# A change to a kernel

A Trainium2 kernel in Tile for eight cores. Each change is traced through the code before it is run; then its result is given, and at the end why.

## The inputs

From the reference program:

~~~python
kernel_name = 'mk_sandwich_d1_jaxref_r8_f4ca7e'
~~~

The reference program's inputs, by name, type and shape, before any split over the cores:

~~~text
L0_attn_x: bfloat16 [8, 512, 128]
L0_attn_w_q: bfloat16 [16, 64, 128]
L0_attn_w_k: bfloat16 [16, 64, 128]
L0_attn_w_v: bfloat16 [16, 64, 128]
L0_attn_w_o: bfloat16 [1024, 128]
L0_ffn_wqkv: bfloat16 [2, 128, 1536]
L0_ffn_q_scale: bfloat16 [2, 64]
L0_ffn_k_scale: bfloat16 [2, 64]
L0_ffn_wo: bfloat16 [2, 512, 128]
L0_ffn_ln_g: bfloat16 [2, 128]
L0_ffn_ln_b: bfloat16 [2, 128]
L0_ffn_w1: bfloat16 [2, 128, 682]
L0_ffn_b1: bfloat16 [2, 682]
L0_ffn_w2: bfloat16 [2, 341, 128]
L0_ffn_b2: bfloat16 [2, 128]
~~~

## The kernel

This version passes the check below. Lines that stand in the diff are not repeated here, as marked.

~~~python
import math
import numpy as np
import ml_dtypes
import concourse.bass as bass
from concourse import mybir
BF = mybir.dt.bfloat16
F32 = mybir.dt.float32
AF = mybir.ActivationFunctionType
OP = mybir.AluOpType
AX = mybir.AxisListType
T = 512
HID = 341
SET_E = "natural_log_exp_and_others"
SET_G = "gelu_and_others"
def input_shard_spec():
    return {"L0_attn_x": (("core_a", "core_b", "hbm"), None, None)}
def _const_mats():
    eye = np.eye(128, dtype=np.float64)
    cen = eye - 1.0 / 128
    cl = cen.copy()
    cl[64:] = 0
    cu = cen.copy()
    cu[:64] = 0
    ones = np.full((128, 128), 1.0 / 128)
    brow = np.zeros((128, 128))
    brow[0] = 1
    brow[32] = 1
    blk = np.zeros((128, 2))
    blk[:64, 0] = 1
    blk[64:, 1] = 1
    key = np.arange(128)[:, None]
    q = np.arange(64)[None, :]
# ... lines 33 to 42 stand in the diff
    half = np.arange(0, dh, 2, dtype=np.float32)
    inv = (1.0 / 10000.0 ** (half / dh)).astype(np.float32)
    t = np.arange(T, dtype=np.float32)
    fr = t[:, None] * inv[None, :]
    fr = np.concatenate([fr, fr], axis=-1).astype(np.float64)
    base = ((half + 0.4 * dh) / (1.4 * dh)).astype(np.float64)
    power = (t.astype(np.float64) - T // 2) / 32.0
    sc = base[None, :] ** power[:, None]
    sc = np.concatenate([sc, sc], axis=-1)
    sgn = np.where(np.arange(dh) < 32, -1.0, 1.0)
    a = np.stack([np.cos(fr) * sc, np.cos(fr) / sc], axis=1)
    b = np.stack([np.sin(fr) * sc * sgn, np.sin(fr) / sc * sgn], axis=1)
    a = a.reshape(4, 128, 2, 64).transpose(1, 0, 2, 3).reshape(128, 512)
    b = b.reshape(4, 128, 2, 64).transpose(1, 0, 2, 3).reshape(128, 512)
    return np.concatenate([a, b], axis=1).astype(np.float32)
def kernel(tc, ins, outs):
    nc = tc.nc
    PS = bass.MemoryType.PSUM
    x = ins["L0_attn_x"]
    out = outs[0]
    ca, cb = _const_mats()
    ca_d = nc.inline_tensor(ca, name="const_a")
    cb_d = nc.inline_tensor(cb, name="const_b")
    rope_d = nc.inline_tensor(_rope_tables(), name="const_rope")
# ... lines 67 to 77 stand in the diff
            ld = nc.scalar.preload_act_table_set(table)
            for i in phase["insts"]:
                tc.add_manual_dep(ld.ins, i.ins.name, nosync, reason="table order")
            phase["load"], phase["insts"] = ld, []
        def act(o, i, f, **kw):
            r = nc.scalar.activation(o, i, f, **kw)
            if phase["load"] is not None:
                tc.add_manual_dep(r.ins, phase["load"].ins.name, nosync, reason="table order")
            phase["insts"].append(r)
            return r
        def M(name="psm"):
            return psM.tile([128, 512], F32, name=name, tag="M")
        xT = cst.tile([128, T], BF, name="xT")
        wT = [cst.tile([128, 1024], BF, name=f"w{i}T") for i in range(3)]
        cat = cst.tile([128, ca_d.shape[1]], BF, name="cat")
        cbt = cst.tile([128, cb_d.shape[1]], BF, name="cbt")
        rope = cst.tile([128, 2, 4, 2, 64], F32, name="rope")
        nc.scalar.dma_start(out=cat[:], in_=ca_d[:, :])
        nc.sync.dma_start_transpose(out=xT[:].unsqueeze(1), in_=x[0])
        for wt, nm in zip(wT, ("L0_attn_w_q", "L0_attn_w_k", "L0_attn_w_v")):
            nc.sync.dma_start_transpose(out=wt[:].unsqueeze(1), in_=ins[nm][:, :, :].flatten_outer_dims())
        new_phase(SET_E)
        eye = cat[:, 0:128]
        cen = cat[:, 128:256]
        ones = cat[:, 256:384]
        blk = cat[:, 384:386]
# ... lines 104 to 118 stand in the diff
        b1z = cst.tile([128, 2, 6, 128], BF, name="b1z")
        V1 = cst.tile([128, 4, 16, 65], BF, name="V1")
# ... lines 121 to 173 stand in the diff
        xn = cst.tile([128, T], BF, name="xn")
        QT = cst.tile([128, 8, T], BF, name="QT")
        KT = cst.tile([128, 8, T], BF, name="KT")
        OT = cst.tile([128, 8, T], BF, name="OT")
# ... lines 178 to 183 stand in the diff
            dps = M("xps")
# ... lines 185 to 257 stand in the diff
                    for j in range(2):
                        for par in range(2):
                            hl = 2 * j + par
                            nc.tensor.matmul(
                                O[:, hl * 65:hl * 65 + 65],
                                lhsT=P[:, par, bi, j, :],
                                rhs=V1[:, kb, 4 * qd + hl, :],
# ... lines 265 to 293 stand in the diff
                o = 32 * hf
                s2 = qk_s[:, l, :, 32 - o:64 - o].unsqueeze(1).to_broadcast([128, 4, 2, 32])
                nc.gpsimd.tensor_tensor(tabB[:, l, :, :, o:o + 32], rope[:, 1, :, :, o:o + 32], s2, OP.mult)
        def prep_ffn(l):
            if l == 0:
                nc.vector.tensor_copy(vecf[:], vecs[:])
            for ag in range(2):
                dst = w1g[:, l, 3 * ag:3 * ag + 3].rearrange("p a b -> p (a b)")[:, 0:HID]
                nc.gpsimd.tensor_scalar(dst, w1[:, l, ag * HID:(ag + 1) * HID], vecf[:, 0, l:l + 1], None, OP.mult)
                bps = M("b1ps")
                nc.tensor.matmul(bps[0:1, 0:HID], lhsT=vecs[:, 1, l:l + 1], rhs=w1[:, l, ag * HID:(ag + 1) * HID], start=True, stop=True)
                full = wk.tile([1, HID], F32, name="b1full")
                nc.vector.tensor_tensor(full[:], bps[0:1, 0:HID], b1r[:, l, ag * HID:(ag + 1) * HID], OP.add)
# ... lines 307 to 320 stand in the diff
            ap = M("aps")
            for p in range(8):
                nc.tensor.matmul(ap[:, :n], lhsT=wo1c[:, p, :], rhs=OT[:, p, cs], start=(p == 0), stop=(p == 7))
            rs = ln_rs(ap[:, :n], n)
# ... lines 325 to 421 stand in the diff
                p = M("gp")
                for ci in range(3):
                    s = slice(ci * 128, (ci + 1) * 128)
                    nc.tensor.matmul(p[:, s], lhsT=b1z[:, l, 3 * ag + ci], rhs=brow, start=True, stop=False)
                    nc.tensor.matmul(p[:, s], lhsT=w1g[:, l, 3 * ag + ci], rhs=hn[:], start=False, stop=True)
# ... lines 427 to 494 stand in the diff
~~~

## The check

Each version is built for the chip and then run in the instruction-level simulator with its race detector on. The run must end, and the outputs must be finite and agree with the reference within bounds. A version can fail by a data race, a semaphore race, a deadlock, NaN or inf, wrong values, a read of memory that it has not written, or a refusal by the build. The simulator fills memory that was never written with NaN and refuses most reads of bytes that still belong to an earlier tile. Tile gives a tile its slot at its first write; tiles of one tag take their slots in the order in which the code first writes them, while other ready work may be reordered; a deadlock over slots is found when the kernel is built. The race detector takes semaphore waits and drains, with what follows from them, as order. Queue order serves between TensorE's matmuls and transposes, except in the row-tile case below; on another engine it does not order a compute instruction's write after an earlier compute instruction's read, whatever the distance. It also counts as data races, when nothing orders them, two engines on one PSUM bank and 32-partition quadrant, reads included; two matmuls from different row tiles of one tiling mode into one bank and quadrant; and two Pool instructions in which different Q7 cores both read or both write the same 16 partitions, the cores being counted from each operand's start partition. A wait on an engine's compute instruction covers its earlier compute instructions. Most reads of SBUF or PSUM bytes last written under another tensor's name are refused, padding included.

## Change 1, to the kernel above

~~~diff
--- before.py
+++ after.py
@@ -33,10 +33,14 @@
     ok = (key - q >= 0) & (key - q <= 64)
     m = np.where(ok, 0.0, -1e30)
     m_first = np.where(ok & (key >= 64), 0.0, -1e30)
-    std = np.concatenate([m, m] * 2, axis=1)
-    first = np.concatenate([m_first, m] * 2, axis=1)
+    std = np.concatenate([m, m] * 4, axis=1)
+    first = np.concatenate([m_first, m] * 4, axis=1)
+    el = eye.copy()
+    el[64:] = 0
+    eu = eye.copy()
+    eu[:64] = 0
     a = np.concatenate([eye, cen, ones, blk], axis=1)
-    b = np.concatenate([cl, cu, brow, std, first], axis=1)
+    b = np.concatenate([cl, cu, brow, std, first, el, eu], axis=1)
     return a.astype(ml_dtypes.bfloat16), b.astype(ml_dtypes.bfloat16)
 def _rope_tables():
     dh = 64
@@ -67,11 +71,9 @@
     nosync = mybir.DependencyInfo(mybir.DependencyClass.NoSync, mybir.DependencyReason.DATA)
     with (
         tc.tile_pool(name="cst", bufs=1) as cst,
-        tc.tile_pool(name="wk", bufs=3) as wk,
+        tc.tile_pool(name="wk", bufs=4) as wk,
         tc.tile_pool(name="pp", bufs=6) as pp,
-        tc.tile_pool(name="psS", bufs=2, space=PS) as psS,
-        tc.tile_pool(name="psO", bufs=1, space=PS) as psO,
-        tc.tile_pool(name="psM", bufs=3, space=PS) as psM,
+        tc.tile_pool(name="psM", bufs=8, space=PS) as psM,
     ):
         phase = {"load": None, "insts": []}
         def new_phase(table):
@@ -104,15 +106,16 @@
         cen_l = cbt[:, 0:128]
         cen_u = cbt[:, 128:256]
         brow = cbt[:, 256:384]
-        m_std = cbt[:, 384:640]
-        m_first = cbt[:, 640:896]
+        m_std = cbt[:, 384:896]
+        m_first = cbt[:, 896:1408]
+        eye_l = cbt[:, 1408:1536]
+        eye_u = cbt[:, 1536:1664]
         wqkv = cst.tile([128, 2, 1536], BF, name="wqkv")
         qk_s = cst.tile([128, 2, 2, 64], BF, name="qk_s")
         wo1 = cst.tile([128, 8, 128], BF, name="wo1")
-        woz = cst.tile([128, 2, 2, 4, 128], BF, name="woz")
+        wo = cst.tile([128, 2, 4, 128], BF, name="wo")
         w1 = cst.tile([128, 2, 2 * HID], BF, name="w1")
-        w2z = cst.tile([128, 2, 2, 3, 128], BF, name="w2z")
-        w2f = cst.tile([128, 3, 128], BF, name="w2f")
+        w2 = cst.tile([128, 2, 3, 128], BF, name="w2")
         b1r = cst.tile([1, 2, 2 * HID], BF, name="b1r")
         vecs = cst.tile([128, 3, 2], BF, name="vecs")
         w1g = cst.tile([128, 2, 6, 128], BF, name="w1g")
@@ -121,53 +124,44 @@
         VO = cst.tile([128, 2, 4, 8, 65], BF, name="VO")
         VE = cst.tile([128, 2, 4, 8, 65], BF, name="VE")
         QK = cst.tile([128, 2, 8, 64 + T], BF, name="QK")
-        OTL = cst.tile([128, 2, 4, T + 2], BF, name="OTL")
-        UT = cst.tile([128, 2, 3, T + 2], BF, name="UT")
-        XS0 = cst.tile([128, T + 1], BF, name="XS0")
+        OTL = cst.tile([128, 2, 4, T], BF, name="OTL")
+        UT = cst.tile([128, 2, 3, T], BF, name="UT")
+        XS = [cst.tile([128, T + 1], BF, name=f"XS{i}") for i in range(4)]
         eps = cst.tile([128, 1], F32, name="eps")
         lnb = cst.tile([128, 1], F32, name="lnb")
         nc.vector.memset(eps[:], 1e-5)
+        mhalf = cst.tile([128, 2], F32, name="mhalf")
+        nc.vector.memset(mhalf[:], -0.5)
         nc.vector.memset(lnb[:], 0.5 * 17 * math.log(2.0))
         nc.gpsimd.memset(V1[:, :, :, 64:65], 1.0)
-        nc.gpsimd.memset(woz[:, :, 0, :, 64:128], 0.0)
-        nc.gpsimd.memset(woz[:, :, 1, :, 0:64], 0.0)
-        nc.gpsimd.memset(w2z[:], 0.0)
-        nc.gpsimd.memset(w2f[:, 2], 0.0)
-        nc.vector.memset(XS0[:], 0.0)
+        nc.gpsimd.memset(w2[64:128, :, 2], 0.0)
+        for t_ in XS:
+            nc.vector.memset(t_[64:128, 0:1], 0.0)
         nc.vector.memset(b1z[:], 0.0)
-        nc.vector.memset(w1g[:], 0.0)
+        nc.vector.memset(w1g[:, :, 2:6:3, 85:128], 0.0)
         sp = nc.sync.dma_start
+        sp(out=wo1[:], in_=ins["L0_attn_w_o"][:, :].rearrange("(k p) d -> p k d", p=128))
         sp(out=wqkv[:, 0], in_=ins["L0_ffn_wqkv"][0])
-        sp(out=wo1[:], in_=ins["L0_attn_w_o"][:, :].rearrange("(k p) d -> p k d", p=128))
         sp(out=cbt[:], in_=cb_d[:, :])
         sp(out=rope[:].rearrange("p a b c d -> p (a b c d)"), in_=rope_d[:, :])
         for i, nm in enumerate(("L0_ffn_q_scale", "L0_ffn_k_scale")):
             sp(out=qk_s[:, :, i, :], in_=ins[nm][:, :].partition_broadcast(128))
-        with nc.allow_non_contiguous_dma(reason="small vectors and half rows"):
+        with nc.allow_non_contiguous_dma(reason="small vectors"):
+            sp(out=wo[:], in_=ins["L0_ffn_wo"][:, :, :].rearrange("l (k p) d -> p l k d", p=128))
+            for i, nm in enumerate(("L0_ffn_ln_g", "L0_ffn_ln_b", "L0_ffn_b2")):
+                sp(out=vecs[:, i, :], in_=ins[nm][:, :].rearrange("l p -> p l"), allow_slow_non_contiguous=True)
+            sp(out=w1[:], in_=ins["L0_ffn_w1"][:, :, :].rearrange("l c n -> c l n"))
+            sp(out=b1r[:], in_=ins["L0_ffn_b1"][:, :].unsqueeze(0))
             for l in range(2):
-                if l == 1:
-                    sp(out=wqkv[:, 1], in_=ins["L0_ffn_wqkv"][1])
-                for h in range(2):
-                    c = slice(64 * h, 64 * h + 64)
-                    sp(out=woz[:, l, h, :, c], in_=ins["L0_ffn_wo"][l].rearrange("(k p) d -> p k d", p=128)[:, :, c])
-                if l == 0:
-                    for i, nm in enumerate(("L0_ffn_ln_g", "L0_ffn_ln_b", "L0_ffn_b2")):
-                        sp(out=vecs[:, i, :], in_=ins[nm][:, :].rearrange("l p -> p l"), allow_slow_non_contiguous=True)
-                    sp(out=w1[:], in_=ins["L0_ffn_w1"][:, :, :].rearrange("l c n -> c l n"))
-                    sp(out=b1r[:], in_=ins["L0_ffn_b1"][:, :].unsqueeze(0))
-                    for h in range(2):
-                        c = slice(64 * h, 64 * h + 64)
-                        sp(out=w2z[:, l, h, 0:2, c], in_=ins["L0_ffn_w2"][l][0:256].rearrange("(k p) d -> p k d", p=128)[:, :, c])
-                        sp(out=w2z[:85, l, h, 2, c], in_=ins["L0_ffn_w2"][l][256:341][:, c])
-                else:
-                    sp(out=w2f[:, 0:2], in_=ins["L0_ffn_w2"][l][0:256].rearrange("(k p) d -> p k d", p=128))
-                    sp(out=w2f[:85, 2], in_=ins["L0_ffn_w2"][l][256:341])
+                sp(out=w2[:, l, 0:2], in_=ins["L0_ffn_w2"][l][0:256].rearrange("(k p) d -> p k d", p=128))
+            sp(out=w2[:85, :, 2], in_=ins["L0_ffn_w2"][:, 256:341].rearrange("l p d -> p l d"))
+            sp(out=wqkv[:, 1], in_=ins["L0_ffn_wqkv"][1])
         def ln_rs(dps, n):
             sq = wk.tile([128, 256], BF, name="lnsq")
             nc.scalar.activation(sq[:, :n], dps, AF.Square)
             vps = M("varps")
             nc.tensor.matmul(vps[:, :n], lhsT=ones, rhs=sq[:, :n], start=True, stop=True)
-            rs = wk.tile([128, 256], F32, name="lnrs", bufs=4)
+            rs = wk.tile([128, 256], F32, name="lnrs")
             act(rs[:, :n], vps[:, :n], AF.Ln, bias=eps[:])
             act(rs[:, :n], rs[:, :n], AF.Exp, scale=-0.5)
             return rs
@@ -178,6 +172,16 @@
         RL = cst.tile([128, 16 + 16, 4], F32, name="RL")
         x1 = cst.tile([128, T], BF, name="x1")
         x1n = cst.tile([128, 4, 128], BF, name="x1n")
+        vecf = cst.tile([128, 3, 2], F32, name="vecf")
+        wo1c = cst.tile([128, 8, 128], BF, name="wo1c")
+        wsum = cst.tile([128, 8], F32, name="wsum")
+        tabA = cst.tile([128, 2, 4, 2, 64], BF, name="tabA")
+        tabB = cst.tile([128, 2, 4, 2, 64], BF, name="tabB")
+        w2c = cst.tile([128, 3, 128], BF, name="w2c")
+        w2s = cst.tile([128, 3], F32, name="w2s")
+        mine = cst.tile([128, 4, 128], BF, name="mine")
+        every = [cst.tile([128, 8, 256], BF, name=f"every{h}") for h in range(2)]
+        st = {"proj": [0, 0], "att": [0] * 4, "step": [0] * 4, "prep": 0}
         def project(h):
             c0 = 256 * h
             cs = slice(c0, c0 + 256)
@@ -185,73 +189,77 @@
             nc.tensor.matmul(dps[:, :256], lhsT=cen, rhs=xT[:, cs], start=True, stop=True)
             rs = ln_rs(dps[:, :256], 256)
             nc.vector.tensor_tensor(xn[:, cs], dps[:, :256], rs[:, :256], OP.mult)
-            k = 0
-            def qk(qd):
-                nonlocal k
+            yield
+            k = h
+            for qd in range(4):
                 for dst, w in ((QT, wT[0]), (KT, wT[1])):
                     ps = M("qkps")
                     p3 = ps[:].rearrange("p (a t) -> p a t", a=2)
                     for i in range(2):
                         p = 2 * qd + i
                         nc.tensor.matmul(p3[:, i, :], lhsT=w[:, p * 128:(p + 1) * 128], rhs=xn[:, cs], start=True, stop=True)
+                    k += 1
                     if k % 2 == 0 and h == 0:
                         nc.scalar.activation(dst[:, 2 * qd:2 * qd + 2, cs], p3, AF.Copy)
                     else:
                         nc.vector.tensor_copy(dst[:, 2 * qd:2 * qd + 2, cs], p3)
-                    k += 1
-            def v(c, i):
-                nonlocal k
-                ps = M("vps")
-                nc.tensor.matmul(ps[:], lhsT=xn[:, c * 128:(c + 1) * 128], rhs=wT[2][:, i * 512:(i + 1) * 512], start=True, stop=True)
-                src = ps[:].rearrange("p (b d) -> p b d", d=64)
-                if k % 2 == 0 and h == 0:
-                    nc.scalar.activation(V1[:, c, 8 * i:8 * i + 8, 0:64], src, AF.Copy)
-                else:
-                    nc.vector.tensor_copy(V1[:, c, 8 * i:8 * i + 8, 0:64], src)
-                k += 1
-            for qd in range(4):
-                qk(qd)
-                v(2 * h + qd % 2, qd // 2)
-        def norm_O(O, idx):
+                if qd % 2 == 0:
+                    i = qd // 2
+                    for c in (2 * h, 2 * h + 1):
+                        ps = M("vps")
+                        nc.tensor.matmul(ps[:], lhsT=xn[:, c * 128:(c + 1) * 128], rhs=wT[2][:, i * 512:(i + 1) * 512], start=True, stop=True)
+                        src = ps[:].rearrange("p (b d) -> p b d", d=64)
+                        if c == 0:
+                            nc.scalar.activation(V1[:, c, 8 * i:8 * i + 8, 0:64], src, AF.Copy)
+                        else:
+                            nc.vector.tensor_copy(V1[:, c, 8 * i:8 * i + 8, 0:64], src)
+                st["proj"][h] = qd + 1
+                yield
+        def norm_O(O, idx, on):
             o3 = O[:, 0:260].rearrange("p (b d) -> p b d", d=65)
             rl = RL[:, idx, :]
             nc.vector.reciprocal(rl.unsqueeze(2), o3[:, :, 64:65])
-            on = wk.tile([128, 256], BF, name="on", bufs=4)
             nc.vector.tensor_tensor(
-                on[:].rearrange("p (b d) -> p b d", d=64), o3[:, :, 0:64],
+                on.rearrange("p (b d) -> p b d", d=64), o3[:, :, 0:64],
                 rl.unsqueeze(2).to_broadcast([128, 4, 64]), OP.mult,
             )
-            tp = psM.tile([128, 2, 128], BF, name="otps", tag="M")
-            for i in range(2):
+        def transposed(on, n):
+            tp = psM.tile([128, n, 128], BF, name="otps", tag="M")
+            for i in range(n):
                 nc.tensor.transpose(tp[:, i, :], on[:, i * 128:(i + 1) * 128], eye)
             return tp
-        def attn1(c):
-            cs = slice(c * 128, (c + 1) * 128)
-            for qd in range(4):
+        quads = [(c, qd) for c in range(4) for qd in range(4)]
+        def attn_lane():
+            while quads:
+                c, qd = quads.pop(0)
+                while st["proj"][0] <= qd or (c >= 2 and st["proj"][1] <= qd):
+                    yield
+                cs = slice(c * 128, (c + 1) * 128)
                 blocks = list(range(c, -1, -1))
                 groups = [blocks[i:i + 2] for i in range(0, len(blocks), 2)]
                 Ps = []
                 for g in groups:
-                    S = psS.tile([128, 2, 512], F32, name="S", tag="S")
+                    S = [M("Se"), M("So")]
                     n = len(g)
                     for bi, kb in enumerate(g):
                         for j in range(2):
                             for par in range(2):
                                 r0 = par * 64
                                 nc.tensor.matmul(
-                                    S[:, par, (bi * 2 + j) * 128:(bi * 2 + j + 1) * 128],
+                                    S[par][:, (bi * 2 + j) * 128:(bi * 2 + j + 1) * 128],
                                     lhsT=KT[r0:r0 + 64, 2 * qd + j, kb * 128:(kb + 1) * 128],
                                     rhs=QT[r0:r0 + 64, 2 * qd + j, cs],
                                     start=True, stop=True,
                                 )
                     P = pp.tile([128, 2, 2, 2, 128], BF, name="P")
-                    act(P[:, :, 0:n].rearrange("p a b j q -> p a (b j q)"), S[:, :, 0:n * 256], AF.Exp, scale=0.125)
-                    if g[0] == c:
-                        for par in range(2):
+                    for par in range(2):
+                        act(P[:, par, 0:n].rearrange("p b j q -> p (b j q)"), S[par][:, 0:n * 256], AF.Exp, scale=0.125)
+                        if g[0] == c:
                             pv = P[:, par, 0]
                             nc.gpsimd.affine_select(pv, pv, pattern=[[0, 2], [1, 128]], compare_op=OP.is_ge, fill=0.0, base=0, channel_multiplier=-1)
                     Ps.append((g, P))
-                O = psO.tile([128, 512], F32, name="O", tag="O")
+                    yield
+                O = M("O")
                 order = [(kb, bi, P) for g, P in Ps for bi, kb in enumerate(g)]
                 order = order[1:] + order[:1]
                 for ki, (kb, bi, P) in enumerate(order):
@@ -265,29 +273,13 @@
                                 start=(ki == 0 and hl == 0), stop=(ki == len(order) - 1),
                                 skip_group_check=True,
                             )
-                tp = norm_O(O, 4 * c + qd)
+                on = wk.tile([128, 256], BF, name="on")
+                norm_O(O, 4 * c + qd, on[:])
+                yield
+                tp = transposed(on, 2)
                 nc.vector.tensor_copy(OT[:, 2 * qd:2 * qd + 2, cs], tp[:])
-        project(0)
-        attn1(0)
-        attn1(1)
-        project(1)
-        vecf = cst.tile([128, 3, 2], F32, name="vecf")
-        wo1c = cst.tile([128, 8, 128], BF, name="wo1c")
-        wsum = cst.tile([128, 8], F32, name="wsum")
-        tabA = cst.tile([128, 2, 4, 2, 64], BF, name="tabA")
-        tabB = cst.tile([128, 2, 4, 2, 64], BF, name="tabB")
-        w2c = cst.tile([128, 3, 128], BF, name="w2c")
-        w2s = cst.tile([128, 3], F32, name="w2s")
-        def prep0():
-            nc.vector.tensor_reduce(wsum[:], wo1[:], AX.X, OP.add)
-            nc.vector.tensor_scalar(wsum[:], wsum[:], 1.0 / 128, None, OP.mult)
-            nc.vector.tensor_tensor(wo1c[:], wo1[:], wsum[:].unsqueeze(2).to_broadcast([128, 8, 128]), OP.subtract)
-            nc.gpsimd.memset(VO[:, :, :, :, 64:65], 1.0)
-            nc.gpsimd.memset(VE[0:64, :, 0], 0.0)
-            nc.gpsimd.memset(QK[:, :, :, 0:64], 0.0)
-            for t_ in (OTL, UT):
-                nc.gpsimd.memset(t_[:, :, :, 0:1], 0.0)
-                nc.gpsimd.memset(t_[:, :, :, T + 1:T + 2], 0.0)
+                st["att"][c] += 1
+                yield
         def prep_tab(l):
             nc.gpsimd.tensor_tensor(tabA[:, l], rope[:, 0], qk_s[:, l].unsqueeze(1).to_broadcast([128, 4, 2, 64]), OP.mult)
             for hf in range(2):
@@ -307,14 +299,44 @@
                 bz = b1z[:, l, 3 * ag:3 * ag + 3].rearrange("p a b -> p (a b)")
                 nc.vector.tensor_copy(bz[0:1, 0:HID], full[:])
                 nc.vector.tensor_tensor(bz[32:33, 0:HID], full[:], bz[0:1, 0:HID], OP.subtract)
-        def prep_w2c():
-            nc.vector.tensor_reduce(w2s[:], w2f[:], AX.X, OP.add)
+                yield
+        def prep():
+            while st["proj"][1] < 1:
+                yield
+            nc.gpsimd.memset(VO[:, :, :, :, 64:65], 1.0)
+            nc.gpsimd.memset(VE[0:64, :, 0], 0.0)
+            nc.gpsimd.memset(QK[:, :, :, 0:64], 0.0)
+            nc.vector.tensor_reduce(wsum[:], wo1[:], AX.X, OP.add)
+            nc.vector.tensor_scalar(wsum[:], wsum[:], 1.0 / 128, None, OP.mult)
+            yield
+            nc.gpsimd.tensor_tensor(wo1c[:], wo1[:], wsum[:].unsqueeze(2).to_broadcast([128, 8, 128]), OP.subtract)
+            prep_tab(0)
+            while st["att"][2] < 2:
+                yield
+            yield from prep_ffn(0)
+            st["prep"] = 1
+            yield from prep_ffn(1)
+            prep_tab(1)
+            st["prep"] = 2
+            nc.vector.tensor_reduce(w2s[:], w2[:, 1], AX.X, OP.add)
             nc.vector.tensor_scalar(w2s[:], w2s[:], 1.0 / 128, None, OP.mult)
-            nc.vector.tensor_tensor(w2c[:], w2f[:], w2s[:].unsqueeze(2).to_broadcast([128, 3, 128]), OP.subtract)
-        prep0()
-        prep_tab(0)
-        attn1(2)
-        attn1(3)
+            yield
+            nc.gpsimd.tensor_tensor(w2c[:], w2[:, 1], w2s[:].unsqueeze(2).to_broadcast([128, 3, 128]), OP.subtract)
+            yield
+            for u in range(4):
+                while st["step"][u] < 4:
+                    yield
+                x1p = psM.tile([128, 128], BF, name="x1p", tag="M")
+                h, j = divmod(u, 2)
+                while st["step"][2 * h + 1] < 4:
+                    yield
+                nc.tensor.transpose(x1p[:], x1[:, 256 * h + j:256 * h + 256:2], eye)
+                nc.vector.tensor_copy(x1n[:, u], x1p[:])
+                yield
+        def skew(dst, u, f):
+            for hp in range(2):
+                r = slice(64 * hp, 64 * hp + 64)
+                f(dst[r, u * 128 + hp:u * 128 + hp + 128], r)
         def resid1(u):
             cs = slice(u * 128, (u + 1) * 128)
             n = 128
@@ -325,97 +347,113 @@
             t1 = wk.tile([128, 128], BF, name="t1")
             nc.vector.tensor_tensor(t1[:], ap[:, :n], rs[:, :n], OP.mult)
             nc.vector.tensor_tensor(x1[:, cs], t1[:], xT[:, cs], OP.add)
+            yield
             dps = M("dps")
             nc.tensor.matmul(dps[:, :n], lhsT=cen, rhs=x1[:, cs], start=True, stop=True)
             rs = ln_rs(dps[:, :n], n)
-            for hp in range(2):
-                r = slice(64 * hp, 64 * hp + 64)
-                nc.vector.tensor_tensor(XS0[r, u * 128 + hp:u * 128 + hp + n], dps[r, :n], rs[r, :n], OP.mult)
-        def local_attn(l, u, XS, XA):
-            cs = slice(u * 128, (u + 1) * 128)
+            skew(XS[0], u, lambda o, r: nc.vector.tensor_tensor(o, dps[r, :n], rs[r, :n], OP.mult))
+            yield
+        def local_attn(l, u, X, XA):
+            c0 = u * 128
+            cs = slice(c0, c0 + 128)
+            SQ = wk.tile([128, 8, 128], BF, name="SQ")
+            for i in range(2):
+                sqp = M("sqp")
+                for b in range(4):
+                    col = i * 512 + b * 128
+                    nc.tensor.matmul(sqp[:, b * 128:(b + 1) * 128], lhsT=wqkv[:, l, col:col + 128], rhs=X[:, cs], start=True, stop=True)
+                nc.scalar.activation(SQ[:, 4 * i:4 * i + 4].rearrange("p a t -> p (a t)"), sqp[:], AF.Square)
+            yield
             vp = M("vp")
-            nc.tensor.matmul(vp[:], lhsT=XS[:, cs], rhs=wqkv[:, l, 1024:1536], start=True, stop=True)
+            nc.tensor.matmul(vp[:], lhsT=X[:, cs], rhs=wqkv[:, l, 1024:1536], start=True, stop=True)
+            ssp = M("ssp")
+            for b in range(8):
+                nc.tensor.matmul(ssp[:, 2 * b:2 * b + 2], lhsT=SQ[:, b, :], rhs=blk, start=True, stop=True)
+            rn = wk.tile([128, 16], F32, name="rn")
+            nc.vector.tensor_scalar(rn[:], ssp[:, 0:16], 1e-24, None, OP.max)
+            act(rn[:], rn[:], AF.Ln, scale=float(2 ** 17))
+            act(rn[:], rn[:], AF.Exp, scale=-0.5, bias=lnb[:])
             nc.scalar.activation(VO[:, l, u, :, 0:64], vp[:].rearrange("p (h d) -> p h d", d=64), AF.Copy)
             nc.sync.dma_start(out=VE[64:128, l, u], in_=VO[0:64, l, u])
             if u < 3:
                 nc.sync.dma_start(out=VE[0:64, l, u + 1], in_=VO[64:128, l, u])
-            for hh in range(2):
-                sqp = M("sqp")
-                for b in range(4):
-                    col = (b // 2) * 512 + (2 * hh + b % 2) * 128
-                    nc.tensor.matmul(sqp[:, b * 128:(b + 1) * 128], lhsT=wqkv[:, l, col:col + 128], rhs=XS[:, cs], start=True, stop=True)
-                SQ = wk.tile([128, 4, 128], BF, name="SQ")
-                nc.scalar.activation(SQ[:].rearrange("p a t -> p (a t)"), sqp[:], AF.Square)
+            yield
+            ms = []
+            for i in range(2):
                 qp = M("qp")
-                for i in range(2):
-                    nc.tensor.matmul(qp[:, i * 256:(i + 1) * 256], lhsT=XS[:, cs], rhs=wqkv[:, l, i * 512 + hh * 256:i * 512 + hh * 256 + 256], start=True, stop=True)
-                for b in range(4):
-                    nc.tensor.matmul(sqp[:, 2 * b:2 * b + 2], lhsT=SQ[:, b, :], rhs=blk, start=True, stop=True)
-                rn = wk.tile([128, 8], F32, name="rn", bufs=4)
-                nc.vector.tensor_scalar(rn[:], sqp[:, 0:8], 1e-24, None, OP.max)
-                act(rn[:], rn[:], AF.Ln, scale=float(2 ** 17))
-                act(rn[:], rn[:], AF.Exp, scale=-0.5, bias=lnb[:])
+                nc.tensor.matmul(qp[:], lhsT=X[:, cs], rhs=wqkv[:, l, i * 512:(i + 1) * 512], start=True, stop=True)
                 qn = wk.tile([128, 8, 64], BF, name="qn")
-                nc.vector.tensor_tensor(qn[:], qp[:].rearrange("p (a d) -> p a d", d=64), rn[:].unsqueeze(2).to_broadcast([128, 8, 64]), OP.mult)
-                q4 = qn[:].rearrange("p (a h) d -> p a h d", a=2)
-                m1 = wk.tile([128, 2, 4, 64], BF, name="m1")
-                m2 = wk.tile([128, 2, 4, 64], BF, name="m2")
-                nc.vector.tensor_tensor(m1[:], q4, tabA[:, l, u].unsqueeze(2).to_broadcast([128, 2, 4, 64]), OP.mult)
+                nc.vector.tensor_tensor(qn[:], qp[:].rearrange("p (a d) -> p a d", d=64), rn[:, 8 * i:8 * i + 8].unsqueeze(2).to_broadcast([128, 8, 64]), OP.mult)
+                m1 = wk.tile([128, 8, 64], BF, name="m1")
+                m2 = wk.tile([128, 8, 64], BF, name="m2")
+                nc.vector.tensor_tensor(m1[:], qn[:], tabA[:, l, u, i].unsqueeze(1).to_broadcast([128, 8, 64]), OP.mult)
                 for hf in range(2):
                     o = 32 * hf
-                    nc.vector.tensor_tensor(m2[:, :, :, o:o + 32], q4[:, :, :, 32 - o:64 - o], tabB[:, l, u, :, o:o + 32].unsqueeze(2).to_broadcast([128, 2, 4, 32]), OP.mult)
+                    nc.vector.tensor_tensor(m2[:, :, o:o + 32], qn[:, :, 32 - o:64 - o], tabB[:, l, u, i, o:o + 32].unsqueeze(1).to_broadcast([128, 8, 32]), OP.mult)
+                ms.append((m1, m2))
+                if i == 0:
+                    yield
+            yield
+            for i in range(2):
                 tp = M("tp")
-                m1f = m1[:].rearrange("p a h d -> p (a h d)")
-                m2f = m2[:].rearrange("p a h d -> p (a h d)")
+                m1f = ms[i][0][:].rearrange("p h d -> p (h d)")
+                m2f = ms[i][1][:].rearrange("p h d -> p (h d)")
                 for b in range(4):
                     s = slice(b * 128, (b + 1) * 128)
                     nc.tensor.matmul(tp[:, s], lhsT=m1f[:, s], rhs=eye, start=True, stop=False)
                     nc.tensor.matmul(tp[:, s], lhsT=m2f[:, s], rhs=eye, start=False, stop=True)
-                nc.scalar.activation(QK[:, l, 4 * hh:4 * hh + 4, 64 + u * 128:64 + (u + 1) * 128], tp[:].rearrange("p (b t) -> p b t", b=4), AF.Copy)
-                S = psS.tile([128, 2, 512], F32, name="SL", tag="S")
-                for par in range(2):
-                    nc.tensor.matmul(S[:, par, 0:256], lhsT=eye, rhs=(m_first if u == 0 else m_std), start=True, stop=False, skip_group_check=True)
-                for j in range(2):
-                    for w in range(2):
-                        for par in range(2):
-                            r0 = par * 64
-                            q0 = u * 128 + w * 64
-                            nc.tensor.matmul(
-                                S[:, par, (j * 2 + w) * 64:(j * 2 + w + 1) * 64],
-                                lhsT=QK[r0:r0 + 64, l, 4 * hh + 2 + j, q0:q0 + 128],
-                                rhs=QK[r0:r0 + 64, l, 4 * hh + j, 64 + q0:128 + q0],
-                                start=False, stop=True, skip_group_check=True,
-                            )
-                P = pp.tile([128, 2, 2, 2, 64], BF, name="PL", bufs=4)
-                act(P[:].rearrange("p a j w q -> p a (j w q)"), S[:, :, 0:256], AF.Exp, scale=8.0)
-                O = psO.tile([128, 512], F32, name="OL", tag="O")
+                nc.scalar.activation(QK[:, l, 4 * i:4 * i + 4, 64 + c0:64 + c0 + 128], tp[:].rearrange("p (b t) -> p b t", b=4), AF.Copy)
+            yield
+            P = pp.tile([128, 2, 4, 2, 64], BF, name="PL")
+            S = [M("Se"), M("So")]
+            for par in range(2):
+                nc.tensor.matmul(S[par][:], lhsT=eye, rhs=(m_first if u == 0 else m_std), start=True, stop=False, skip_group_check=True)
+            for j in range(4):
+                for w in range(2):
+                    for par in range(2):
+                        r0 = par * 64
+                        q0 = c0 + w * 64
+                        nc.tensor.matmul(
+                            S[par][:, (j * 2 + w) * 64:(j * 2 + w + 1) * 64],
+                            lhsT=QK[r0:r0 + 64, l, 4 + j, q0:q0 + 128],
+                            rhs=QK[r0:r0 + 64, l, j, 64 + q0:128 + q0],
+                            start=False, stop=True, skip_group_check=True,
+                        )
+            for par in range(2):
+                act(P[:, par].rearrange("p j w q -> p (j w q)"), S[par][:], AF.Exp, scale=8.0)
+            yield
+            on = wk.tile([128, 512], BF, name="onl")
+            for hh in range(2):
+                O = M("OL")
                 for w in (1, 0):
                     for j in range(2):
                         for par in range(2):
                             hl = 2 * j + par
                             nc.tensor.matmul(
                                 O[w * 64:(w + 1) * 64, hl * 65:hl * 65 + 65],
-                                lhsT=P[:, par, j, w, :],
+                                lhsT=P[:, par, 2 * hh + j, w, :],
                                 rhs=(VO if w else VE)[:, l, u, 4 * hh + hl, :],
                                 start=(hl == 0), stop=True, skip_group_check=True,
                             )
-                t4 = norm_O(O, 16 + 8 * l + 2 * u + hh)
-                nc.vector.tensor_copy(OTL[:, l, 2 * hh:2 * hh + 2, 1 + u * 128:1 + (u + 1) * 128], t4[:])
-            c0, n = u * 128, 128 + (u == 3)
+                norm_O(O, 16 + 8 * l + 2 * u + hh, on[:, hh * 256:(hh + 1) * 256])
+            yield
+            t4 = transposed(on, 4)
+            nc.vector.tensor_copy(OTL[:, l, :, cs], t4[:])
+            yield
             yp = M("yp")
-            nc.tensor.matmul(yp[:, :n], lhsT=eye, rhs=XS[:, c0:c0 + n], start=True, stop=False)
+            n = 128
+            nc.tensor.matmul(yp[:, :n], lhsT=eye_l, rhs=X[:, cs], start=True, stop=False)
+            nc.tensor.matmul(yp[:, :n], lhsT=eye_u, rhs=X[:, c0 + 1:c0 + 129], start=False, stop=False)
             for p in range(4):
-                for hp in range(2):
-                    nc.tensor.matmul(yp[:, :n], lhsT=woz[:, l, hp, p, :], rhs=OTL[:, l, p, 1 - hp + c0:1 - hp + c0 + n], start=False, stop=(p == 3 and hp == 1))
-            nc.vector.tensor_copy(XA[:, c0:c0 + n], yp[:, :n])
-        def ffn_norm(l, u, XA):
+                nc.tensor.matmul(yp[:, :n], lhsT=wo[:, l, p, :], rhs=OTL[:, l, p, cs], start=False, stop=(p == 3))
+            skew(XA, u, lambda o, r: nc.vector.tensor_copy(o, yp[r, :n]))
+            yield
+        def ffn_norm(l, u, XA, hn):
             cs = slice(u * 128, (u + 1) * 128)
             dps = M("fps")
             nc.tensor.matmul(dps[:, :128], lhsT=cen, rhs=XA[:, cs], start=True, stop=True)
             rs = ln_rs(dps[:, :128], 128)
-            hn = wk.tile([128, 128], BF, name="hn", bufs=4)
             nc.vector.tensor_tensor(hn[:], dps[:, :128], rs[:, :128], OP.mult)
-            return hn
         def ffn_gate(l, u, hn):
             ps = []
             for ag in (1, 0):
@@ -427,68 +465,100 @@
                 ps.append(p)
             g = wk.tile([128, 384], BF, name="g")
             act(g[:], ps[0][:, 0:384], AF.Gelu)
-            nc.vector.tensor_tensor(UT[:, l, :, 1 + u * 128:1 + (u + 1) * 128], ps[1][:, 0:384].rearrange("p (a t) -> p a t", a=3), g[:].rearrange("p (a t) -> p a t", a=3), OP.mult)
+            nc.vector.tensor_tensor(UT[:, l, :, u * 128:(u + 1) * 128], ps[1][:, 0:384].rearrange("p (a t) -> p a t", a=3), g[:].rearrange("p (a t) -> p a t", a=3), OP.mult)
         def ffn_out(u, XA, XN):
-            c0, n = u * 128, 128 + (u == 3)
+            c0, n = u * 128, 128
+            cs = slice(c0, c0 + 128)
             yp = M("y2")
-            nc.tensor.matmul(yp[:, :n], lhsT=eye, rhs=XA[:, c0:c0 + n], start=True, stop=False)
+            nc.tensor.matmul(yp[:, :n], lhsT=eye_l, rhs=XA[:, cs], start=True, stop=False)
+            nc.tensor.matmul(yp[:, :n], lhsT=eye_u, rhs=XA[:, c0 + 1:c0 + 129], start=False, stop=False)
             for ci in range(3):
-                for hp in range(2):
-                    nc.tensor.matmul(yp[:, :n], lhsT=w2z[:, 0, hp, ci, :], rhs=UT[:, 0, ci, 1 - hp + c0:1 - hp + c0 + n], start=False, stop=(ci == 2 and hp == 1))
-            nc.vector.tensor_scalar(XN[:, c0:c0 + n], yp[:, :n], vecf[:, 2, 0:1], None, OP.add)
-            if u == 0:
-                nc.vector.memset(XN[64:128, 0:1], 0.0)
-        XA0 = cst.tile([128, T + 1], BF, name="XA0")
-        XN0 = cst.tile([128, T + 1], BF, name="XN0")
-        XA1 = cst.tile([128, T + 1], BF, name="XA1")
+                nc.tensor.matmul(yp[:, :n], lhsT=w2[:, 0, ci, :], rhs=UT[:, 0, ci, cs], start=False, stop=(ci == 2))
+            skew(XN, u, lambda o, r: nc.vector.tensor_scalar(o, yp[r, :n], vecf[r, 2, 0:1], None, OP.add))
         XB = cst.tile([128, T + 1], BF, name="XB")
-        for u in range(4):
-            resid1(u)
-            local_attn(0, u, XS0, XA0)
-        prep_ffn(0)
-        prep_ffn(1)
-        prep_tab(1)
-        prep_w2c()
-        hns = [ffn_norm(0, u, XA0) for u in range(4)]
-        for u in range(4):
-            x1p = psM.tile([128, 128], BF, name="x1p", tag="M")
-            nc.tensor.transpose(x1p[:], x1[:, u * 128:(u + 1) * 128], eye)
-            nc.vector.tensor_copy(x1n[:, u], x1p[:])
-        new_phase(SET_G)
-        for u in range(4):
-            ffn_gate(0, u, hns[u])
-            ffn_out(u, XA0, XN0)
-        new_phase(SET_E)
-        hns = []
-        for u in range(4):
-            local_attn(1, u, XN0, XA1)
-            hns.append(ffn_norm(1, u, XA1))
-            c0, n = u * 128, 128 + (u == 3)
-            nc.gpsimd.tensor_scalar(XB[:, c0:c0 + n], XA1[:, c0:c0 + n], vecf[:, 2, 1:2], None, OP.add)
-        new_phase(SET_G)
-        for u in range(4):
-            ffn_gate(1, u, hns[u])
-        new_phase(SET_E)
-        mine = cst.tile([128, 4, 128], BF, name="mine")
-        every = cst.tile([128, 8, 512], BF, name="every")
-        for u in range(4):
+        hns = {}
+        def gates(l, h):
+            new_phase(SET_G)
+            for u in (2 * h, 2 * h + 1):
+                ffn_gate(l, u, hns[l, u])
+            if (l, h) != (1, 1):
+                new_phase(SET_E)
+        def final(h):
             fp = M("fp")
-            c0 = u * 128
-            nc.tensor.matmul(fp[:, :128], lhsT=XB[:, c0:c0 + 128], rhs=cen_l, start=True, stop=False)
-            nc.tensor.matmul(fp[:, :128], lhsT=XB[:, c0 + 1:c0 + 129], rhs=cen_u, start=False, stop=False)
-            for ci in range(3):
-                nc.tensor.matmul(fp[:, :128], lhsT=UT[:, 1, ci, 1 + c0:129 + c0], rhs=w2c[:, ci, :], start=False, stop=(ci == 2))
-            scr = wk.tile([128, 128], BF, name="scr")
-            var = wk.tile([128, 1], F32, name="fvar", bufs=4)
-            nc.scalar.activation(scr[:], fp[:, :128], AF.Square, accum_out=var[:])
-            act(var[:], var[:], AF.Ln, scale=1.0 / 128, bias=eps[:])
-            act(var[:], var[:], AF.Exp, scale=-0.5)
-            nc.vector.scalar_tensor_tensor(mine[:, u, :], fp[:, :128], var[:], x1n[:, u, :], OP.mult, OP.add)
-        with tc.collective(replica_groups=[list(range(8))], shared_outs=[every[:]], sems=1) as cc:
-            (recv,) = cc.sems
-            cc.remote_dma_broadcast_einops(every[:], mine[:].rearrange("p j d -> p (j d)"), remote_sem=recv, repeat="R p f -> S p R f")
-            cc.wait_inc(recv, 16, acquire=[every[:]])
-        e4 = every[:].rearrange("p r (u d) -> p r u d", u=4)
-        o4 = out[:, :, :].rearrange("r (u p) d -> p r u d", p=128)
-        for r in range(8):
-            (nc.sync if r % 2 else nc.scalar).dma_start(out=o4[:, r], in_=e4[:, r])
+            b0 = 256 * h
+            var = wk.tile([128, 2], F32, name="fvar")
+            for j in range(2):
+                s = slice(j * 128, (j + 1) * 128)
+                nc.tensor.matmul(fp[:, s], lhsT=XB[:, b0 + j:b0 + 256:2], rhs=cen_l, start=True, stop=False)
+                nc.tensor.matmul(fp[:, s], lhsT=XB[:, b0 + 1 + j:b0 + 257:2], rhs=cen_u, start=False, stop=False)
+                for ci in range(3):
+                    nc.tensor.matmul(fp[:, s], lhsT=UT[:, 1, ci, b0 + j:b0 + 256:2], rhs=w2c[:, ci, :], start=False, stop=(ci == 2))
+                scr = wk.tile([128, 128], BF, name="scr")
+                nc.scalar.activation(scr[:], fp[:, s], AF.Square, accum_out=var[:, j:j + 1])
+            nc.gpsimd.tensor_scalar(var[:], var[:], 1.0 / 128, 1e-5, OP.mult, OP.add)
+            nc.gpsimd.tensor_tensor(var[:], var[:], mhalf[:], OP.pow)
+            for j in range(2):
+                s = slice(j * 128, (j + 1) * 128)
+                nc.vector.scalar_tensor_tensor(mine[:, 2 * h + j, :], fp[:, s], var[:, j:j + 1], x1n[:, 2 * h + j, :], OP.mult, OP.add)
+        def tile_lane(u):
+            while st["att"][u] < 4:
+                yield
+            yield from resid1(u)
+            for l in range(2):
+                X, XA = XS[2 * l], XS[2 * l + 1]
+                yield from local_attn(l, u, X, XA)
+                while st["prep"] < l + 1:
+                    yield
+                hn = wk.tile([128, 128], BF, name="hn", bufs=8)
+                hns[l, u] = hn
+                ffn_norm(l, u, XA, hn)
+                if l == 1:
+                    skew(XB, u, lambda o, r: nc.gpsimd.tensor_scalar(o, XA[r, u * 128 + r.start // 64:u * 128 + r.start // 64 + 128], vecf[r, 2, 1:2], None, OP.add))
+                ready.add((l, u))
+                yield
+                while (l, u // 2) not in gated:
+                    yield True
+                if l == 0:
+                    ffn_out(u, XA, XS[2])
+                yield
+        ready, gated = set(), set()
+        def gate_lane():
+            for l, h in ((0, 0), (0, 1), (1, 0), (1, 1)):
+                while not {(l, 2 * h), (l, 2 * h + 1)} <= ready:
+                    yield
+                gates(l, h)
+                gated.add((l, h))
+                yield
+        def run(lanes):
+            live = list(lanes)
+            rounds = 0
+            while live:
+                rounds += 1
+                assert rounds < 2000, st
+                for g in list(live):
+                    try:
+                        next(g)
+                    except StopIteration:
+                        live.remove(g)
+        def counted(u):
+            g = tile_lane(u)
+            while True:
+                if u and st["step"][u - 1] <= st["step"][u]:
+                    yield
+                    continue
+                before = st["att"][u]
+                try:
+                    r = next(g)
+                except StopIteration:
+                    st["step"][u] = 10 ** 6
+                    return
+                if before == 4 and not r:
+                    st["step"][u] += 1
+                yield
+        run([project(0), attn_lane(), attn_lane(), project(1), counted(0), counted(1), counted(2), counted(3), gate_lane(), prep()])
+        with tc.collective(replica_groups=[list(range(8))], shared_outs=[e[:] for e in every], sems=2) as cc:
+            for h in range(2):
+                final(h)
+                cc.remote_dma_broadcast_einops(every[h][:], mine[:, 2 * h:2 * h + 2].rearrange("p j d -> p (j d)"), remote_sem=cc.sems[h], repeat="R p f -> S p R f")
+                cc.wait_inc(cc.sems[h], 16, acquire=[every[h][:]])
+                nc.sync.dma_start(out=out[:, 256 * h:256 * h + 256, :].rearrange("r (p j) d -> p r (j d)", j=2), in_=every[h][:])
~~~

### Trace

1. Hunks in order.
- Constants: masks doubled to 512 columns; `el` and `eu` appended to `cb` (now 1664 columns).
- Pools: `wk` 4 buffers; `psS` and `psO` go; `psM` has 8 slots of tag "M".
- Weights: `woz`, `w2z`, `w2f` become `wo`, `w2`.
- State: `OTL` and `UT` lose their margin columns; `XS` is four `[128, T+1]` tiles; new `mhalf`; memsets narrowed; loads reordered.
- Stage 1: `project`, `attn_lane` and `prep` become generators.
- Local attention and FFN: `skew` writes; `eye_l`/`eye_u` matmuls replace `eye`; one pass over eight heads.
- Tail: `gates`, `final` with a Pool `pow`, lanes run by `run`, two collective halves on two semaphores, and a new output layout.

2. Constants. `cl`, `cu`, `brow` take 0:384, `std` 384:896, `first` 896:1408, `el` 1408:1536, `eu` 1536:1664. The slices of `cbt` agree. `m_std` is [128, 512], matching `S[par][:]`, one bank of 512 fp32.

3. PSUM space. Eight slots of tag "M" at one bank each fill the eight banks. The BF16 tile `[128, 4, 128]` takes 1 KiB, so it fits one slot.

4. Do row tiles collide in a bank? `S = [M("Se"), M("So")]` puts par 0 (rows 0–63) and par 1 (rows 64–127) in separate tiles. The mask matmul before them uses all 128 rows, another tiling mode, and TensorE starts and finishes matmuls in order. No collision there.

5. First-matmul flags in `OL`. For w=1 the output is partitions 64–127 and hl=0 has `start`; for w=0 it is 0–63. The Trainium skill's PSUM page has the bits cleared per bank and written quadrant, so the two halves are independent, and hl=1..3 overwrite where their bits are clear. Sound.

6. Can slots deadlock? `m1` and `m2` have 4 slots, yet a lane keeps two of each until its `tp` step. With four lanes in step, the i=0 trips fill all four slots and lane 0's i=1 write is the fifth. It waits for lane 0's `tp` for i=0, which reads `ms[0]` only. That `tp` needs an "M" slot after the i=1 `qp` tiles. Those are freed by `qn` writes, whose four slots come free once the i=0 `m1`/`m2` are done. So `tp` runs, slot 1 is freed, and the fifth write goes on. No cycle. `onl`, `rn` and `SQ` have at most one live tile per lane, which four slots hold.

7. `w2` padding. `nc.gpsimd.memset(w2[64:128, :, 2], 0.0)` zeroes rows 64–127 of block 2, then the DMA writes rows 0–84. Rows 85–127 stay zero, and blocks 0 and 1 are loaded whole. `w1g[:, :, 2:6:3, 85:128]` zeroes blocks 2 and 5, while flat columns 0:341 end at block 2, column 84. Every byte is written.

8. Pool partitions. That memset starts at partition 64, so core 0 writes 64–79, where `V1`'s memset before it used core 4. The bytes differ. Read literally, the check's Q7 clause could count this pair; whether it asks for shared bytes is not printed. It remains a possible race, as does the upper half of the `XB` skew.

9. Who writes every byte of `XS`? The whole-tile memset has gone, and what remains is `nc.vector.memset(t_[64:128, 0:1], 0.0)`. The skew writes `dst[r, u * 128 + hp:u * 128 + hp + 128]`:
- u=0: rows 0–63 get columns 0–127, rows 64–127 get 1–128.
- u=2: rows 0–63 get 256–383, rows 64–127 get 257–384.
- u=3: rows 0–63 get 384–511, rows 64–127 get 385–512.

Column 512 of rows 0–63 has no writer. The old code memset `XS0` whole and gave u=3 a width of 129.

10. Is that column read? In `local_attn`, `nc.tensor.matmul(yp[:, :n], lhsT=eye_u, rhs=X[:, c0 + 1:c0 + 129], start=False, stop=False)` runs at u=3 with c0=384, so it reads columns 385–512 on all 128 partitions. It includes `XS[0][0:64, 512]`.

11. Do the zeros of `eye_u` shield it? `eu[:64] = 0` makes rows 0–63 of the stationary operand zero, but the contraction still forms 0 times the cell, and 0 times NaN is NaN. The memory was never written, so the simulator holds NaN there, and the tile sits in the `bufs=1` pool `cst` under its own name. If the simulator lets that read through, column 127 of `yp` becomes NaN in all 128 output rows. Nothing masks it: `skew(XA, u, ...)` copies `yp[r, :n]` into `XS[1]`.

12. Where does it go? The upper half of that column lands in `XS[1][64:128, 512]` and the lower half in column 511. `ffn_norm` takes `XA[:, 384:512]`, so `hn` and `UT` would carry NaN for that token. `ffn_out` repeats the pattern on `XS[1]`. The old form read only the written or zeroed columns.

13. `XB` is worse. It is not in `XS` and has no memset: rows 64–127 of column 0 and rows 0–63 of column 512 have no writer. `final(0)` reads `XB[:, b0 + j:b0 + 256:2]` with b0=0, j=0, which takes in column 0 of rows 64–127 against the zero rows of `cen_l`. If that read goes through, it is NaN in one output row even without step 11. `final(1)` with j=1 reads 258 to 512 by 2 and meets the other hole.

14. Tail. `mhalf` is written whole, `var` is filled by both `accum_out` writes, and the Pool operands lie in SBUF. `every[h]` viewed `[128, 8, 256]` matches `out` rows 256h+2p+j, as the stride-2 `x1` transposes do. Each half waits for 16 on its own semaphore. These close.

15. Weighing. The unwritten column is met on every schedule, first in layer 0's `yp` at u=3, and if its read goes through it turns finite arithmetic into NaN. A Pool race from step 8 is possible, not certain. The bytes belong to no earlier tile, so the unwritten cell should not show as a refused stale read; it may show as NaN, with G as the near alternative. The forecast is NaN on the way.

Verdict before the run: it produces NaN or inf (chance of passing: 4 in 100).

### Result

The version was refused by the build.

~~~text
ValueError: Not enough space for pool "pp" with 24 kb per partition, max_allocated=0 in MemoryType.SB. There was 19.6875 kb per partition left
Pool allocated at kernel.py:88
~~~

## Trying a fix

Pool "pp" asks 24 kb; 19.6875 kb is left. `P` has 1024 BF elements per partition, 2 kb; the widened `PL` has the same, and change 1 dropped its `bufs=4`. Six slots each make 12 + 12. Each of two attention lanes holds at most two `P`, each of four tile lanes one `PL`; five and four slots need 18 kb. The build hid the unwritten cells of steps 9 to 13. Below u=3 the `eye_u` read also takes rows 0–63 of column c0+128, which the next lane may write later, so whole-tile memsets of `XS` and `XB` are needed. The Pool instructions of step 8 that start at partition 64 put cores 0–3 where whole-tile ones put cores 4–7; VectorE takes them over.

~~~diff
--- before.py
+++ after.py
@@ -73,5 +73,5 @@
         tc.tile_pool(name="cst", bufs=1) as cst,
         tc.tile_pool(name="wk", bufs=4) as wk,
-        tc.tile_pool(name="pp", bufs=6) as pp,
+        tc.tile_pool(name="pp", bufs=5) as pp,
         tc.tile_pool(name="psM", bufs=8, space=PS) as psM,
     ):
@@ -135,7 +135,7 @@
         nc.vector.memset(lnb[:], 0.5 * 17 * math.log(2.0))
         nc.gpsimd.memset(V1[:, :, :, 64:65], 1.0)
-        nc.gpsimd.memset(w2[64:128, :, 2], 0.0)
+        nc.vector.memset(w2[64:128, :, 2], 0.0)
         for t_ in XS:
-            nc.vector.memset(t_[64:128, 0:1], 0.0)
+            nc.vector.memset(t_[:], 0.0)
         nc.vector.memset(b1z[:], 0.0)
         nc.vector.memset(w1g[:, :, 2:6:3, 85:128], 0.0)
@@ -405,5 +405,5 @@
                 nc.scalar.activation(QK[:, l, 4 * i:4 * i + 4, 64 + c0:64 + c0 + 128], tp[:].rearrange("p (b t) -> p b t", b=4), AF.Copy)
             yield
-            P = pp.tile([128, 2, 4, 2, 64], BF, name="PL")
+            P = pp.tile([128, 2, 4, 2, 64], BF, name="PL", bufs=4)
             S = [M("Se"), M("So")]
             for par in range(2):
@@ -477,4 +477,5 @@
             skew(XN, u, lambda o, r: nc.vector.tensor_scalar(o, yp[r, :n], vecf[r, 2, 0:1], None, OP.add))
         XB = cst.tile([128, T + 1], BF, name="XB")
+        nc.vector.memset(XB[:], 0.0)
         hns = {}
         def gates(l, h):
@@ -514,5 +515,5 @@
                 ffn_norm(l, u, XA, hn)
                 if l == 1:
-                    skew(XB, u, lambda o, r: nc.gpsimd.tensor_scalar(o, XA[r, u * 128 + r.start // 64:u * 128 + r.start // 64 + 128], vecf[r, 2, 1:2], None, OP.add))
+                    skew(XB, u, lambda o, r: nc.vector.tensor_scalar(o, XA[r, u * 128 + r.start // 64:u * 128 + r.start // 64 + 128], vecf[r, 2, 1:2], None, OP.add))
                 ready.add((l, u))
                 yield
~~~

18 kb fits into 19.6875 kb, with 1.6875 kb to spare, and the slots match the most live tiles per lane. The memsets make every cell met by a zero row of the constants finite, and tracked accesses order them before the skew writes. No Pool compute instruction printed here then starts at partition 64. The risk left is a deadlock over the single "M" tag or the `wk` slots, or a fault in the left-out lines. A pass is somewhat likelier than not. Chance of passing: 62 in 100.

The patched version passed the check.

The run confirms that the build fits and the check passes; it was not run on a chip. The patch cures the space fault and the unwritten reads. "whole-tile memsets of `XS` and `XB` are needed" overstates: rows 64–127 of column 0 and rows 0–63 of the columns read ahead would do. No run shows that the two moves from Pool to VectorE were needed; they give up the change's choice of engine there.

## Why change 1 failed

The rule that decides the case comes from the code and the message: a pool reserves slots times tile size for each tag, whatever is live at once. Before the change `PL` was half as large and had its own count of four, which kept `pp` at 16 KiB. The change also raises `wk` from three buffers to four, which lowers what is left.

The second fault has its rule from the check: a version can fail by a read of memory that it has not written, and memory that was never written holds NaN. A zero row of `eye_u` or `cen_l` does not shield a matmul from it: the cell is read all the same, and 0 times NaN is NaN. The whole memset of `XS0` had protected the skewed reads of that tile.

On a chip. The build refuses this version, so no program exists and nothing reaches a chip.

The trace in hindsight. Step 3 counted only PSUM, and no step added up SBUF. Step 4 quoted the neighbouring S tiles and step 6 counted slots for `m1`, `m2`, `onl`, `rn` and `SQ`, but neither visited the `PL` tile. That the pools still fitted was assumed. The shape and the missing `bufs=4` were in sight, and `name="wk", bufs=4` adds a third to each `wk` tag that had the default of three, besides an `SQ` tile of twice the size and a new `onl`: growth too large to skip the sum. The amount left is given by the message.

Steps 9 to 13 describe a separate fault, which was not run alone, because the build stopped first; the patched version clears those cells. They looked at the last tile's column and at `XB`, not at the columns that `eye_u` reads ahead for u below 3. Step 15 ranked NaN first although a build refusal precedes any execution. Step 8's possible Pool races stay unconfirmed: the patched version moved both places off Pool, so its pass does not show that they raced.

To carry over. When a change adds or enlarges a tile, drops its own `bufs=` or raises a pool's default, multiply each tag's bytes by the slot count that now applies and add up the pools in SBUF as well as PSUM before tracing data.
